# A change to a kernel

A Trainium2 kernel in raw Bass. Each change is traced through the code before it is run; then its result is given, and at the end why.

## The reference

~~~python
import numpy as np
import jax
import jax.numpy as jnp
def _softmax(x, axis=-1):
    return jax.nn.softmax(x, axis=axis)
def _gelu(x):
    return jax.nn.gelu(x, approximate=True)
def _silu(x):
    return jax.nn.silu(x)
def _sigmoid(x):
    return jax.nn.sigmoid(x)
def _layernorm(x, axis=-1, eps=1e-05):
    m = jnp.mean(x, axis=axis, keepdims=True)
    v = jnp.var(x, axis=axis, keepdims=True)
    return (x - m) / jnp.sqrt(v + eps)
def _scatter_add(tgt, idx, src, axis=0):
    return tgt.at[idx].add(src)
def _segment_sum(src, seg, n):
    return jax.ops.segment_sum(src, seg, n)
kernel_name = 'mk_rec_standalone_d1_rec_r8_d40e78'
def setup_inputs(seed: int=0):
    np.random.seed(seed)
    _w = jnp.asarray
    def _rec_inputs():
        import jax
        import jax.numpy as jnp
        _rk = jax.random.key(seed)
        r_inputs = -0.000612844 + 1.00049 * jax.random.normal(jax.random.fold_in(_rk, 1), (512, 50, 32), jnp.float32)
        return r_inputs
    r_inputs = _rec_inputs()
    def _L0_rec_setup():
        import jax, jax.numpy as jnp
        import numpy as np
        key = jax.random.key(seed)
        k1, k2 = jax.random.split(key)
        B, F, E = (256, 50, 32)
        inputs = jax.random.normal(k1, (B, F, E), dtype=jnp.float32)
        limit = np.sqrt(6.0 / (E + E)).astype(np.float32)
        bilinear_kernel = jax.random.uniform(k2, (F, E, E), dtype=jnp.float32, minval=-limit, maxval=limit)
        return {'inputs': inputs, 'bilinear_kernel': bilinear_kernel, 'field_size': F, 'embedding_size': E}
    _L0_rec_all = _L0_rec_setup()
    _L0_rec_in = {k: v for k, v in _L0_rec_all.items() if k in ('bilinear_kernel',)}
    del _L0_rec_all
    return {'r_inputs': r_inputs, 'L0_rec_bilinear_kernel': _L0_rec_in['bilinear_kernel']}
def reference(r_inputs, L0_rec_bilinear_kernel):
    import jax
    import jax.numpy as jnp
    def _L0_rec_ref(inputs, bilinear_kernel, field_size, embedding_size):
        import jax, jax.numpy as jnp
        import numpy as np
        x = jnp.reshape(inputs, (-1, field_size, embedding_size))
        proj = jnp.einsum('bfe,feg->bfg', x, bilinear_kernel)
        out = proj[:, :, None, :] * x[:, None, :, :]
        B = x.shape[0]
        return out.reshape(B, field_size * field_size, embedding_size)
    y = _L0_rec_ref(r_inputs, L0_rec_bilinear_kernel, 50, 32)
    return y
_drawn_inputs = setup_inputs
def setup_inputs(seed=0):
    import zlib
    import numpy as np
    out = dict(_drawn_inputs(seed))
    spreads = {}
    factors = {}
    for name, (base, spread) in spreads.items():
        noise = np.random.default_rng([zlib.crc32(name.encode()), seed]).standard_normal(out[name].shape)
        drawn = base * np.exp(spread * noise) if base else spread * noise
        out[name] = jnp.asarray(drawn.astype(out[name].dtype))
    for name, factor in factors.items():
        out[name] = (out[name] * factor).astype(out[name].dtype)
    return out
~~~

## The kernel

This version passes the check below.

~~~python
import concourse.bass as bass
from concourse import mybir
from contextlib import ExitStack
P = 128
RING = 27
GROUP = 4
LOTS = [1, 3] + [4] * 11 + [2] + ([4] * 12 + [2]) * 3
HEAD_LOTS = 2
BANKS = 6
IN_FLIGHT = 8
CHUNKS = [2, 2, 3, 5, 7, 8] + [9] * 19 + [2]
POOL_LOTS = [3, 6]
def spans(counts):
    at = 0
    for n in counts:
        yield at, at + n
        at += n
def field_products_kernel(nc: bass.Bass, x: bass.AP, w: bass.AP, out: bass.AP):
    fp32 = mybir.dt.float32
    ALU = mybir.AluOpType
    B, F, E = x.shape
    TILES = B // P
    ROW = F * E
    FIELDS = TILES * F
    HEAD = ROW // 2
    lots = list(spans(LOTS))
    chunks = list(spans(CHUNKS))
    assert TILES * P == B and lots[-1][1] == FIELDS and chunks[-1][1] == FIELDS
    assert all(a // RING == (b - 1) // RING for a, b in chunks)
    pool_fields = [f for n in POOL_LOTS for f in range(*lots[n])]
    cuts = sorted({a for a, _ in lots} | {a for a, _ in chunks} | set(range(0, FIELDS, F)) | {FIELDS})
    pieces = [(a, b) for a, b in zip(cuts, cuts[1:]) if a not in pool_fields]
    pieces_until = [sum(e <= b for _, e in pieces) for b in range(FIELDS + 1)]
    pool_until = [sum(f < b for f in pool_fields) for b in range(FIELDS + 1)]
    lot_of = [n for n, (a, b) in enumerate(lots) for _ in range(a, b)]
    chunk_of = [c for c, (a, b) in enumerate(chunks) for _ in range(a, b)]
    def times_stored(c):
        return 16 * (c // IN_FLIGHT + 1)
    x_rows = x.rearrange("(p t) f e -> p (t f e)", p=P)
    w_rows = w.rearrange("f e g -> e f g")
    out_rows = out.rearrange("(p t) q e -> p (t q e)", p=P)
    with ExitStack() as ctx:
        def sb(name, shape):
            return ctx.enter_context(nc.sbuf_tensor(name, shape, fp32, align_bytes=256))
        def ps(name, shape):
            return ctx.enter_context(nc.psum_tensor(name, shape, fp32))
        def sem(name):
            return ctx.enter_context(nc.semaphore(name))
        ring = sb("ring", [P, RING * ROW])
        x_sb = sb("x_sb", [P, TILES * ROW])
        w_sb = sb("w_sb", [P, ROW])
        w_first = sb("w_first", [E, GROUP * E])
        ident = sb("ident", [P, P])
        xT_first = sb("xT_first", [E, GROUP * P])
        xT = sb("xT", [P, 2 * P])
        proj_sb = sb("proj_sb", [P, len(POOL_LOTS) * GROUP * E])
        xT_ps = ps("xT_ps", [P, 2 * 512])
        proj_ps = ps("proj_ps", [P, BANKS * 512])
        x_head_loaded = sem("x_head_loaded")
        x_tile_loaded = sem("x_tile_loaded")
        x_loaded = sem("x_loaded")
        w_first_loaded = sem("w_first_loaded")
        w_zero = sem("w_zero")
        w_loaded = [sem(f"w_loaded{i}") for i in range(GROUP)]
        ident_zero = sem("ident_zero")
        ident_ready = sem("ident_ready")
        transposed = sem("transposed")
        xT_ready = sem("xT_ready")
        projected = sem("projected")
        filled = sem("filled")
        proj_copied = sem("proj_copied")
        pool_filled = sem("pool_filled")
        stored = [sem(f"stored{s}") for s in range(IN_FLIGHT)]
        w_fields = w_sb[:, :].rearrange("e (f g) -> e f g", g=E)
        with nc.Block() as block:
            @block.sync
            def _(sp):
                sp.dma_start(x_sb[:, 0:HEAD], x_rows[:, 0:HEAD]).then_inc(x_head_loaded, 16)
                sp.dma_start(x_sb[:, HEAD:ROW], x_rows[:, HEAD:ROW]).then_inc(x_tile_loaded, 16)
                sp.wait_ge(w_zero, 2)
                for i in range(GROUP):
                    sp.dma_start(w_fields[i * E:(i + 1) * E, i:F:GROUP, :],
                                  w_rows[:, i:F:GROUP, :]).then_inc(w_loaded[i], 16)
                sp.dma_start(x_sb[:, ROW:TILES * ROW], x_rows[:, ROW:TILES * ROW]).then_inc(x_loaded, 16)
                for c, (a, b) in enumerate(chunks):
                    if c >= IN_FLIGHT:
                        sp.wait_ge(stored[c % IN_FLIGHT], times_stored(c - IN_FLIGHT))
                    if pieces_until[b] > pieces_until[a]:
                        sp.wait_ge(filled, pieces_until[b])
                    if pool_until[b] > pool_until[a]:
                        sp.wait_ge(pool_filled, pool_until[b])
                    slot = a % RING
                    sp.dma_start(out_rows[:, a * ROW:b * ROW],
                                 ring[:, slot * ROW:(slot + b - a) * ROW]).then_inc(stored[c % IN_FLIGHT], 16)
                for c in range(len(chunks) - IN_FLIGHT, len(chunks)):
                    sp.wait_ge(stored[c % IN_FLIGHT], times_stored(c))
            @block.gpsimd
            def _(pool):
                nc.gpsimd.memset(w_sb[:, HEAD:ROW], 0.0).then_inc(w_zero, 1)
                nc.gpsimd.memset(ident[:, :], 0.0).then_inc(ident_zero, 1)
                pool.wait_ge(ident_zero, 1)
                nc.gpsimd.affine_select(out=ident[:, :], in_=ident[:, :], compare_op=ALU.not_equal, fill=1.0,
                                        base=0, pattern=[[-1, P]], channel_multiplier=1).then_inc(ident_ready, 1)
                pool.wait_ge(x_head_loaded, 16)
                pool.wait_ge(x_tile_loaded, 16)
                for k, f in enumerate(pool_fields):
                    pool.wait_ge(proj_copied, k // GROUP + 1)
                    nc.gpsimd.tensor_tensor(
                        out=ring[:, f * ROW:(f + 1) * ROW].rearrange("p (j e) -> p j e", e=E),
                        in0=x_sb[:, 0:ROW].rearrange("p (j e) -> p j e", e=E),
                        in1=proj_sb[:, k * E:(k + 1) * E].rearrange("p (a g) -> p a g", a=1)
                        .to_broadcast([P, F, E]),
                        op=ALU.mult).then_inc(pool_filled, 1)
            @block.vector
            def _(dve):
                nc.vector.memset(w_sb[:, 0:HEAD], 0.0).then_inc(w_zero, 1)
                dve.wait_ge(x_head_loaded, 16)
                dve.wait_ge(x_tile_loaded, 16)
                freed = 0
                for a, b in pieces:
                    if a == F:
                        dve.wait_ge(x_loaded, 16)
                    while b > RING and freed <= chunk_of[b - 1 - RING]:
                        dve.wait_ge(stored[freed % IN_FLIGHT], times_stored(freed))
                        freed += 1
                    n = lot_of[a]
                    dve.wait_ge(projected, n + 1)
                    fields = b - a
                    slot = a % RING
                    x_col = (a // F) * ROW
                    proj_col = (n % BANKS) * 512 + (a - lots[n][0]) * E
                    nc.vector.tensor_tensor(
                        out=ring[:, slot * ROW:(slot + fields) * ROW].rearrange("p (i j e) -> p i j e", i=fields, e=E),
                        in0=x_sb[:, x_col:x_col + ROW].rearrange("p (a j e) -> p a j e", a=1, e=E)
                        .to_broadcast([P, fields, F, E]),
                        in1=proj_ps[:, proj_col:proj_col + fields * E].rearrange("p (i a g) -> p i a g", a=1, g=E)
                        .to_broadcast([P, fields, F, E]),
                        op=ALU.mult).then_inc(filled, 1)
            @block.scalar
            def _(act):
                act.dma_start(w_first[:, :].rearrange("e (f g) -> e f g", g=E),
                              w_rows[:, 0:GROUP, :]).then_inc(w_first_loaded, 16)
                for n, (a, b) in enumerate(lots):
                    half = (n % 2) * 512
                    act.wait_ge(transposed, n + 1)
                    if n < HEAD_LOTS:
                        nc.scalar.copy(xT_first[:, a * P:b * P],
                                       xT_ps[0:E, half:half + (b - a) * P]).then_inc(xT_ready, 1)
                        continue
                    if n >= HEAD_LOTS + 2:
                        act.wait_ge(projected, n - 1)
                    rows = (b - a) * E
                    nc.scalar.copy(xT[0:rows, (n % 2) * P:(n % 2 + 1) * P],
                                   xT_ps[0:rows, half:half + P]).then_inc(xT_ready, 1)
                    if n - 1 in POOL_LOTS:
                        k = POOL_LOTS.index(n - 1) * GROUP * E
                        bank = ((n - 1) % BANKS) * 512
                        act.wait_ge(projected, n)
                        nc.scalar.copy(proj_sb[:, k:k + GROUP * E],
                                       proj_ps[:, bank:bank + GROUP * E]).then_inc(proj_copied, 1)
            @block.tensor
            def _(pe):
                def transpose(n):
                    a, b = lots[n]
                    half = (n % 2) * 512
                    if n >= 2:
                        pe.wait_ge(xT_ready, n - 1)
                    if a <= F // 2 < b:
                        pe.wait_ge(x_tile_loaded, 16)
                    if a == F:
                        pe.wait_ge(x_loaded, 16)
                    if n < HEAD_LOTS:
                        for i in range(b - a):
                            last = nc.tensor.transpose(xT_ps[0:E, half + i * P:half + (i + 1) * P],
                                                       x_sb[:, (a + i) * E:(a + i + 1) * E], ident[:, :])
                    else:
                        last = nc.tensor.transpose(xT_ps[0:(b - a) * E, half:half + P], x_sb[:, a * E:b * E],
                                                   ident[:, :])
                    last.then_inc(transposed, 1)
                def project(n):
                    a, b = lots[n]
                    bank = (n % BANKS) * 512
                    pe.wait_ge(xT_ready, n + 1)
                    if n - BANKS in POOL_LOTS:
                        pe.wait_ge(proj_copied, POOL_LOTS.index(n - BANKS) + 1)
                    elif n >= BANKS:
                        pe.wait_ge(filled, pieces_until[lots[n - BANKS][1]])
                    if n < HEAD_LOTS:
                        for i in range(b - a):
                            last = nc.tensor.matmul(proj_ps[:, bank + i * E:bank + (i + 1) * E],
                                                    xT_first[:, (a + i) * P:(a + i + 1) * P],
                                                    w_first[:, (a + i) * E:(a + i + 1) * E], start=True, stop=True)
                    else:
                        rows = (b - a) * E
                        f = a % F
                        last = nc.tensor.matmul(proj_ps[:, bank:bank + rows],
                                                xT[0:rows, (n % 2) * P:(n % 2 + 1) * P],
                                                w_sb[0:rows, f * E:f * E + rows], start=True, stop=True)
                    last.then_inc(projected, 1)
                pe.wait_ge(ident_ready, 1)
                pe.wait_ge(x_head_loaded, 16)
                transpose(0)
                pe.wait_ge(w_first_loaded, 16)
                for n in range(len(lots)):
                    if n + 1 < len(lots):
                        transpose(n + 1)
                    if n == HEAD_LOTS:
                        for i in range(GROUP):
                            pe.wait_ge(w_loaded[i], 16)
                    project(n)
_INS = ['r_inputs', 'L0_rec_bilinear_kernel']
def kernel(**inputs):
    import numpy as _np
    import concourse.bacc as _bacc
    from concourse import mybir as _mybir
    from concourse.bass_utils import run_bass_kernel_spmd as _run
    nc = _bacc.Bacc("TRN2", target_bir_lowering=False, num_devices=1)
    arrays, args = {}, []
    for name in _INS:
        a = _np.ascontiguousarray(inputs[name])
        arrays[f"in_{name}_dram"] = a
        args.append(nc.dram_tensor(f"in_{name}_dram", a.shape, _mybir.dt.from_np(a.dtype), kind="ExternalInput").ap())
    b, f, e = inputs['r_inputs'].shape
    out = nc.dram_tensor("out_0_dram", (b, f * f, e), _mybir.dt.float32, kind="ExternalOutput").ap()
    field_products_kernel(nc, *args, out)
    r = _run(nc, [arrays], core_ids=[0])
    return r.results[0]["out_0_dram"]
~~~

## The check

Each version is built for the chip and then run in the instruction-level simulator with its race detector on. The run must end, and the outputs must be finite and agree with the reference within bounds. A version can fail by a data race, a semaphore race, a deadlock, NaN or inf, wrong values, a read of memory that it has not written, or a refusal by the build. The simulator fills memory that was never written with NaN and refuses most reads of bytes that still belong to an earlier tile. The race detector takes semaphore waits and drains, with what follows from them, as order. Queue order serves between TensorE's matmuls and transposes, except in the row-tile case below; on another engine it does not order a compute instruction's write after an earlier compute instruction's read, whatever the distance. It also counts as data races, when nothing orders them, two engines on one PSUM bank and 32-partition quadrant, reads included; two matmuls from different row tiles of one tiling mode into one bank and quadrant; and two Pool instructions in which different Q7 cores both read or both write the same 16 partitions, the cores being counted from each operand's start partition. A wait on an engine's compute instruction covers its earlier compute instructions. Most reads of SBUF or PSUM bytes last written under another tensor's name are refused, padding included.

## Change 1, to the kernel above

~~~diff
--- before.py
+++ after.py
@@ -62,6 +62,8 @@
         w_first_loaded = sem("w_first_loaded")
         w_zero = sem("w_zero")
         w_loaded = [sem(f"w_loaded{i}") for i in range(GROUP)]
+        w_turned_ready = sem("w_turned_ready")
+        w_placed = sem("w_placed")
         ident_zero = sem("ident_zero")
         ident_ready = sem("ident_ready")
         transposed = sem("transposed")
@@ -71,16 +73,20 @@
         proj_copied = sem("proj_copied")
         pool_filled = sem("pool_filled")
         stored = [sem(f"stored{s}") for s in range(IN_FLIGHT)]
+        w_raw = ring[:, (RING - 2) * ROW:(RING - 2) * ROW + E * E]
+        w_turned = ring[:, (RING - 1) * ROW:(RING - 1) * ROW + E * E]
+        w_whole = w.rearrange("f e g -> f (e g)")
         w_fields = w_sb[:, :].rearrange("e (f g) -> e f g", g=E)
+        w_first_fields = w_first[:, :].rearrange("e (f g) -> e f g", g=E)
+        def place_weights(copy, i):
+            count = len(range(i, F, GROUP))
+            return copy(w_fields[i * E:(i + 1) * E, i:F:GROUP, :],
+                        w_turned[i * E:(i + 1) * E, 0:count * E].rearrange("e (j g) -> e j g", g=E))
         with nc.Block() as block:
             @block.sync
             def _(sp):
                 sp.dma_start(x_sb[:, 0:HEAD], x_rows[:, 0:HEAD]).then_inc(x_head_loaded, 16)
                 sp.dma_start(x_sb[:, HEAD:ROW], x_rows[:, HEAD:ROW]).then_inc(x_tile_loaded, 16)
-                sp.wait_ge(w_zero, 2)
-                for i in range(GROUP):
-                    sp.dma_start(w_fields[i * E:(i + 1) * E, i:F:GROUP, :],
-                                  w_rows[:, i:F:GROUP, :]).then_inc(w_loaded[i], 16)
                 sp.dma_start(x_sb[:, ROW:TILES * ROW], x_rows[:, ROW:TILES * ROW]).then_inc(x_loaded, 16)
                 for c, (a, b) in enumerate(chunks):
                     if c >= IN_FLIGHT:
@@ -101,6 +107,10 @@
                 pool.wait_ge(ident_zero, 1)
                 nc.gpsimd.affine_select(out=ident[:, :], in_=ident[:, :], compare_op=ALU.not_equal, fill=1.0,
                                         base=0, pattern=[[-1, P]], channel_multiplier=1).then_inc(ident_ready, 1)
+                pool.wait_ge(w_zero, 2)
+                pool.wait_ge(w_turned_ready, 1)
+                place_weights(nc.gpsimd.tensor_copy, 0).then_inc(w_placed, 1)
+                place_weights(nc.gpsimd.tensor_copy, 1).then_inc(w_placed, 1)
                 pool.wait_ge(x_head_loaded, 16)
                 pool.wait_ge(x_tile_loaded, 16)
                 for k, f in enumerate(pool_fields):
@@ -114,6 +124,10 @@
             @block.vector
             def _(dve):
                 nc.vector.memset(w_sb[:, 0:HEAD], 0.0).then_inc(w_zero, 1)
+                for i in range(GROUP):
+                    dve.wait_ge(w_loaded[i], 16)
+                nc.vector.transpose(out=w_turned.rearrange("e (j g) -> e g j", g=E),
+                                    in_=w_raw.rearrange("j (e g) -> j g e", g=E)).then_inc(w_turned_ready, 1)
                 dve.wait_ge(x_head_loaded, 16)
                 dve.wait_ge(x_tile_loaded, 16)
                 freed = 0
@@ -138,8 +152,10 @@
                         op=ALU.mult).then_inc(filled, 1)
             @block.scalar
             def _(act):
-                act.dma_start(w_first[:, :].rearrange("e (f g) -> e f g", g=E),
-                              w_rows[:, 0:GROUP, :]).then_inc(w_first_loaded, 16)
+                for i in range(GROUP):
+                    count = len(range(i, F, GROUP))
+                    act.dma_start(w_raw[i * E:i * E + count, :], w_whole[i:F:GROUP, :]).then_inc(w_loaded[i], 16)
+                act.dma_start(w_first_fields, w_rows[:, 0:GROUP, :]).then_inc(w_first_loaded, 16)
                 for n, (a, b) in enumerate(lots):
                     half = (n % 2) * 512
                     act.wait_ge(transposed, n + 1)
@@ -149,6 +165,11 @@
                         continue
                     if n >= HEAD_LOTS + 2:
                         act.wait_ge(projected, n - 1)
+                    if n == HEAD_LOTS:
+                        act.wait_ge(w_zero, 2)
+                        act.wait_ge(w_turned_ready, 1)
+                        place_weights(nc.scalar.copy, 2).then_inc(w_placed, 1)
+                        place_weights(nc.scalar.copy, 3).then_inc(w_placed, 1)
                     rows = (b - a) * E
                     nc.scalar.copy(xT[0:rows, (n % 2) * P:(n % 2 + 1) * P],
                                    xT_ps[0:rows, half:half + P]).then_inc(xT_ready, 1)
@@ -205,8 +226,7 @@
                     if n + 1 < len(lots):
                         transpose(n + 1)
                     if n == HEAD_LOTS:
-                        for i in range(GROUP):
-                            pe.wait_ge(w_loaded[i], 16)
+                        pe.wait_ge(w_placed, GROUP)
                     project(n)
 _INS = ['r_inputs', 'L0_rec_bilinear_kernel']
 def kernel(**inputs):
~~~

### Trace

1. The hunks, in order.
   - New semaphores `w_turned_ready` and `w_placed`.
   - New views: `w_raw` is ring slot 25, columns 40000..41023; `w_turned` is ring slot 26, columns 41600..42623. Both have 128 partitions. `w_whole` views DRAM `w` as [50, 1024], and `place_weights` is a helper.
   - SP loses `wait_ge(w_zero, 2)` and the four strided weight loads into `w_sb`.
   - Pool gains two waits and the copies for i=0 and 1 into `w_sb`.
   - DVE gains four waits and one `transpose` of `w_raw` into `w_turned`.
   - ACT gains four DMAs into `w_raw` and, at n=2, two waits and the copies for i=2 and 3.
   - PE waits `w_placed` >= 4 in place of the four `w_loaded` waits.

2. Index algebra.
   - DMA i puts field i+4j in partition 32i+j, with column e*32+g.
   - The transpose input is `"j (e g) -> j g e"`, [128, 32, 32]: for each g, a block of 32 partitions j by 32 columns e. The output `"e (j g) -> e g j"` places that block at partition 32i+e, column j*32+g. The Trainium skill's Vector engine page says the DVE transposes independent 32x32 blocks, which suits this layout.
   - `place_weights` for i=1 reads columns 0:13*32 as [32, 13, 32] and writes fields 1,5,...,49 of `w_fields` at partitions 32..63. That matches the removed loads. For i=3, count is 12 and the last field is 47.
   - The layout is right.

3. Does the matmul still see the same zeros? For lot 2 (fields 4..7), `w_sb[0:128, 128:256]` needs a block diagonal. The off-diagonal blocks come from the memsets, both behind `w_zero` >= 2. Pool and ACT each wait on that before copying, and PE waits for their copies. The removed SP wait has its replacement here.

4. Pool neighbours. The Pool memset writes `w_sb[:, 800:1600]` with core 2 on partitions 32..47, and copy i=1 writes the same partitions with core 0, counting from its start partition. `pool.wait_ge(w_zero, 2)` can pass only after that memset has incremented, so the two are ordered. Copies i=0 and i=1 touch partitions 0..31 and 32..63, disjoint in source and destination. Both operands are SBUF. This closes.

5. Semaphore arithmetic. `w_placed` gets 2 from Pool and 2 from ACT, and only the full 4 is waited for. Each `w_loaded[i]` has one DMA and is awaited at 16. `w_turned_ready` gets one increment. No threshold can be met by a different subset.

6. Could the engines lock?
   - PE runs transpose(0), transpose(1), project(0), transpose(2), project(1), then transpose(3) on `xT_ready` >= 2, then waits `w_placed`.
   - ACT copies lots 0 and 1 (`xT_ready` = 2), gets `transposed` = 3, and waits for the DVE transpose.
   - DVE needs only the four loads, which ACT issued first.
   - Pool places its two copies before its `x_head_loaded` waits.
   - PE then has 4, and `xT_ready` = 3 lets project(2) run. No cycle.

7. Reuse of slots 25 and 26. Fields 25 and 26 are written by DVE pieces, while `w_raw` was read by an earlier DVE instruction and `w_turned` by Pool and ACT. Is the write ordered after those reads? DVE waits `projected` >= n+1 for a lot with n above 2. That follows project(2), which follows `w_placed` = 4, which follows `w_turned_ready`. All the reads have finished by then. The pool fields are 8..11 and 20..23, so Pool's products touch neither slot. Output chunks covering 25 and 26 wait for `filled`. No race here.

8. Who writes every byte that the transpose reads?
   - The loads are `act.dma_start(w_raw[i * E:i * E + count, :], w_whole[i:F:GROUP, :])`. With `count` = 13, 13, 12, 12 they fill partitions 0..12, 32..44, 64..75 and 96..107: 50 partitions.
   - The transpose operand is `in_=w_raw.rearrange("j (e g) -> j g e", g=E)` with no partition slice, so it reads all 128.
   - Partitions 13..31, 45..63, 76..95 and 108..127 of columns 40000..41023 are 78 partitions of 4 KiB each.

9. Is there an earlier writer for those 78? The `ring` buffer is written only by DVE products, Pool products and now these DMAs and the transpose. Field 25 is the first product in slot 25, and step 7 places it after the transpose. The memsets touch `w_sb` and `ident` only. So on every schedule the bytes are unwritten and hold the simulator's NaN when the transpose reads them.

10. Would the NaN reach the result? Unwritten rows j >= count become columns j*32+g with j >= count, and `place_weights` stops at `count * E`. For i=2 it reads columns 0:384, j = 0..11 only. The garbage therefore stays in unused columns of `w_turned`, later overwritten by field 26. The output would be finite and correct. The read itself remains: the check can fail a version for reading memory that it has not written, whether or not the value is used.

11. Remaining places. ACT copies at partitions 64 and 96 are SBUF to SBUF, with source and destination in the same quadrant. The four DMAs issued by ACT write disjoint partitions. `w_first` is still loaded whole before PE uses it. No growth in SBUF, since both scratch areas lie inside `ring`.

12. Weighing. Ordering, counts, layout and slot reuse hold. The one fault is certain on every schedule: the DVE transpose reads 78 partitions of `w_raw` that no instruction has written. The expected failure is a refused read of unwritten memory at that transpose, before any output is formed. The remaining doubt is whether the check tolerates NaN that is merely moved and then dropped.

Verdict before the run: it reads memory that it has not written, or goes out of bounds (chance of passing: 22 in 100).

### Result

The version read memory that it had not written, or went out of bounds.

~~~text
RuntimeError: Attempt to read data for sbuf tensor ring (id: 6) accessed memory that's partially uninitialized
~~~

## Trying a fix

Steps 8 and 9 found it. The message's tensor `ring` (id 6) holds `w_raw`, slot 25; "partially uninitialized" fits the 50 written and 78 unwritten partitions. A zero fill must precede the four loads, because whole 32x32 blocks must be readable.

~~~diff
--- before.py
+++ after.py
@@ -63,4 +63,5 @@
         w_zero = sem("w_zero")
         w_loaded = [sem(f"w_loaded{i}") for i in range(GROUP)]
+        w_raw_zero = sem("w_raw_zero")
         w_turned_ready = sem("w_turned_ready")
         w_placed = sem("w_placed")
@@ -124,4 +125,5 @@
             @block.vector
             def _(dve):
+                nc.vector.memset(w_raw, 0.0).then_inc(w_raw_zero, 1)
                 nc.vector.memset(w_sb[:, 0:HEAD], 0.0).then_inc(w_zero, 1)
                 for i in range(GROUP):
@@ -153,4 +155,5 @@
             @block.scalar
             def _(act):
+                act.wait_ge(w_raw_zero, 1)
                 for i in range(GROUP):
                     count = len(range(i, F, GROUP))
~~~

The memset writes all 128 partitions of `w_raw`. ACT waits for it before issuing the loads, and DVE waits for all four loads before the transpose, so every byte read is written and ordered. The memset waits for nothing, so no cycle arises, and it takes no new SBUF. The remaining risk is a second fault at the transpose's three-dimensional patterns or the later copies, which the refused read may have hidden. Chance of passing: 87 in 100.

The patched version failed with a data race.

~~~text
RaceCondition: Serialization hazard (Pool instruction with Q7 core 2 reading SBUF partitions 32-47 then Pool instruction with Q7 core 0 reading SBUF partitions 32-47): the earlier instruction is Pool instruction #8 and engine Pool is only synchronized with Pool instructions through #6 when the current instruction issues; two Q7 cores both reading, or both writing, the same 16 SBUF partitions at the same time can corrupt data and hang the Pool engine (seen on trn2 hardware). Make the Pool engine wait for the earlier instruction's completion before it issues the current one.
Earlier instruction:
I-140 :  PL TensorScalarAffineSelect out=[dt.float32@ident_set:[[128, 128], [1, 128]]] in=[R[Pool_val_1065353216_141], dt.float32@ident_set:[[128, 128], [1, 128]]] base=0 pattern=[[-1, 128]] channel_multiplier=1 compare_op=AluOpType.not_equal fill_value=nan  update:S[ident_ready]++1
[cut]
~~~

### A second try, on top of the first

The unwritten read is gone; a second fault that it hid now shows, and step 4 missed it. The earlier instruction is the `affine_select` on `ident`: Q7 core 2 reads partitions 32-47. The cut part likely names the copy i=1 of `place_weights`, which starts at partition 32, so core 0 reads 32-47. Different bytes do not excuse this. Pool waits `w_zero` and `w_turned_ready`, neither of which follows the `affine_select`. Change 1 put the copies there. Its writes clash likewise. Pool must wait for `ident_ready` before the copies. Afterwards the first product, with cores 2 and 3 on partitions 32-63, follows copy i=1 through `proj_copied`, `projected` and `w_placed` at `GROUP`, so it needs no further wait. Copies i=0 and i=1 share no partitions.

~~~diff
--- before.py
+++ after.py
@@ -110,4 +110,5 @@
                                         base=0, pattern=[[-1, P]], channel_multiplier=1).then_inc(ident_ready, 1)
                 pool.wait_ge(w_zero, 2)
+                pool.wait_ge(ident_ready, 1)
                 pool.wait_ge(w_turned_ready, 1)
                 place_weights(nc.gpsimd.tensor_copy, 0).then_inc(w_placed, 1)
~~~

`ident_ready` is raised once, by the `affine_select` itself, so a wait at 1 orders both copies after its reads and writes. PE's own wait on the same semaphore is unaffected, and no cycle arises since the `affine_select` waits only for `ident_zero`. The later products are ordered by the chain through `proj_copied`. What remains is a wrong transpose layout or a further hidden race, since this run stopped before the products. Chance of passing: 86 in 100.

The patched version passed the check.

The pass confirms both repairs together; the patched version was not run on a chip. The zero fill defines the bytes, and the `ident_ready` wait orders the two Pool instructions. That the later one was copy i=1 was inferred from left-out lines, but no other Pool instruction starts at partition 32. Given up: `act.wait_ge(w_raw_zero, 1)` also holds back the `w_first` load, which does not touch `w_raw`; issuing the `w_first` load first and waiting before the four `w_raw` loads would avoid that.

## Why change 1 failed

Two rules decide the case. The first comes from the check: a DVE read of bytes that no instruction has written fails, even if the values are dropped. Before the change the weight loads went straight into `w_sb`, and nothing read `ring` before a product had filled it.

By the code only the checker objects to that read. The Trainium skill's Vector engine page describes independently transposed 32x32 blocks, and `place_weights` stops at `0:count * E`. Stale bytes on a chip would stay unused; no chip run shows it.

The second rule is that Q7 cores are counted from the operand's start partition, so Pool instructions with different starts can put two cores on the same 16 partitions, even in different tensors. Where both instructions read, or both write, those partitions, Pool needs a wait that covers the earlier one, or an explicit drain, between them. Before the change every Pool compute instruction started at partition 0, so each core kept its own partitions. This hazard is real on trn2.

The trace in hindsight. The forecast of the first failure was right, and step 8 decided it, with step 9 ruling out an earlier writer. The 78 recount as 19+19+20+20.

Step 4's "This closes" is too early: it tested copy i=1 against the `w_sb` memset and copy i=0 only, and left out the `affine_select` on `ident`. The second run reported that hazard, so step 12's "The one fault" is wrong, and so is its statement that the ordering holds. The patched version adds `pool.wait_ge(ident_ready, 1)`. The products needed no added wait, since `proj_copied` already follows all four copies.

The result settles step 12's doubt for this DVE transpose: unwritten data that it moves and that is then dropped is refused.

To carry over. When a full-tile transpose replaces loads that matched their readers, count the partitions the new DMAs write against those the transpose operand reads. With a DVE transpose, a remainder that no one uses later is still a refused read. When an operand of a Pool compute instruction starts at a different partition from those of earlier ones, test it against every earlier Pool compute instruction not yet waited for, whatever the tensor, and test the later ones against it.
